# A change to a kernel

A Trainium2 kernel in raw Bass. Each change is traced through the code before it is run; then its result is given, and at the end why.

## The inputs

The reference program's inputs, by name, type and shape:

~~~text
x: float32 [4, 512, 512]
ctx_512: float32 [4, 512, 128]
L0_xattn_W_k: float32 [128, 128]
L0_xattn_b_k: float32 [128]
L0_xattn_ln_gamma: float32 [512]
L0_xattn_ln_beta: float32 [512]
L0_ffn_Wg: float32 [8, 512]
L0_ffn_W1: float32 [8, 352, 512]
L0_ffn_W2: float32 [8, 352, 512]
L0_ffn_W3: float32 [8, 512, 352]
~~~

## The kernel

This version passes the check below. Parts that the changes do not touch are left out, as marked.

~~~python
from contextlib import ExitStack
import numpy as np
import concourse.bass as bass
from concourse import mybir
ALU = mybir.AluOpType
ACT = mybir.ActivationFunctionType
F32, F16, BF16, I32, U32 = mybir.dt.float32, mybir.dt.float16, mybir.dt.bfloat16, mybir.dt.int32, mybir.dt.uint32
AX = mybir.AxisListType
P = 128
B, N, D = 4, 512, 512
C = 128
E, H = 8, 352
T = B * N
TPB = N // P
G = T // P
DC = D // P
HCH = [(0, 128), (128, 128), (256, 96)]
HC = len(HCH)
TOPK = 2
NT = (TOPK * T + E * (P - 1)) // P
NQ = NT + 1
ROW = D + 4
XEPS, SEPS = 1e-5, 1e-6
NTHR = T // P
W12N, W3N = DC * 2 * H, HC * D
WH = W12N // 2
EARLY = 2
XAHEAD = 8
FIRST = -3
W3_ORDER = (4, 5, 6, 7, 0, 1, 2, 3)
W3_LOAD_SLOT = (11, 12, 13, 14, 14, 15, 15, 16)
WARM_GATHER = 36
WARM_ROWS = 10
WARM_DRAIN = 6
WARM_SLOT = 4
WARM_LATE = 12
WARM_START = 55
PART = (0, G - TPB, G)
GROUPS = ((0, 4), (4, 4), (8, 4), (12, 2), (14, 2))
NG = len(GROUPS)
NSCALE = 2.0 ** 10
WSCALE = 2.0 ** 15
def wait(eng, sem, value):
    if isinstance(value, int) and value <= 0:
        return
    eng.wait_ge(sem, value)
def build(nc, x, xT, ctxT, wkT, bk, gamma, beta, wgT, w12, w3, out):
    ctx = ExitStack()
    with ctx:
        def sb(name, shape, dt=F32):
            return ctx.enter_context(nc.sbuf_tensor(name, shape, dt))
        def sem(name):
            return ctx.enter_context(nc.semaphore(name))
        bank = [ctx.enter_context(nc.psum_tensor(f"bank{i}", [P, 512], F32)) for i in range(8)]
        n_table = nc.dram_tensor("n_table", [T, ROW], F32, kind="Internal").ap()
# ... lines 56 to 60 left out
        xT_s = stage[:, 0:DC * N]
# ... lines 62 to 86 left out
        iota = sb("iota", [P, P])
        thr = sb("thr", [P, NTHR])
        tok1 = sb("tok1", [P, G])
# ... lines 90 to 149 left out
        qstart = sb("qstart", [P, 1])
        sel = sb("sel", [P, NQ], F16)
        tabT = sb("tabT", [P, P], F16)
        posi = sb("posi", [P, G * TOPK], I32)
        qi = sb("qi", [P, G * TOPK], I32)
        ri = sb("ri", [P, G * TOPK], I32)
        qf = sb("qf", [P, G * TOPK], F16)
        rf = sb("rf", [P, G * TOPK], F16)
        steps8 = sb("steps8", [P, P, TPB * TOPK], F16)
        tok16 = sb("tok16", [P, G, TOPK], F16)
        tfree = sb("tfree", [P, 2 * NQ])
        gidx = sb("gidx", [P, NQ], U32)
        sidx = sb("sidx", [P, NQ], U32)
        ecol = sb("ecol", [P, NQ])
        ecoli = sb("ecoli", [P, NQ], I32)
        COLS = TPB * TOPK
        oh_r = xT_s[:, 0:P * COLS].bitcast(F16).rearrange("p (a r c) -> p a r c", r=P, c=COLS)
        oh_c = xT_s[:, P * COLS:2 * P * COLS].bitcast(F16).rearrange("p (a r c) -> p a r c", r=P, c=COLS)
        cmp_t = beta_s[:, 0:NQ * E].rearrange("p (t e) -> p t e", e=E)
        zrow = prod_s
        w3junk = [Wp[:, 0:W3N].bitcast(BF16), L_s[:, :, :].rearrange("p a n -> p (a n)")[:, 0:W3N // 2].bitcast(BF16)]
        ng = [ng_s[:, k, :] for k in range(3)]
        nTm = [v[:, :].bitcast(F16) for v in (kvg_s, kv_s)]
        act_a = [L_s[:, k, 0:H] for k in range(2)]
# ... lines 174 to 204 left out
        s_dl, s_ed, s_wd, s_w1, s_w2, s_wi = [sem(n) for n in ("s_dl", "s_ed", "s_wd", "s_w1", "s_w2", "s_wi")]
        s_bn, s_mv, s_va, s_al, s_S, s_T, s_L, s_E, s_ei, s_x1 = [
            sem(n) for n in ("s_bn", "s_mv", "s_va", "s_al", "s_S", "s_T", "s_L", "s_E", "s_ei", "s_x1")]
        s_xn, s_sq, s_vd, s_vr, s_rs, s_n, s_nTp, s_nT, s_nTv, s_scp, s_top, s_ti = [
            sem(n) for n in ("s_xn", "s_sq", "s_vd", "s_vr", "s_rs", "s_n", "s_nTp", "s_nT", "s_nTv", "s_scp", "s_top", "s_ti")]
        s_r = sem("s_r")
        s_oh, s_cs, s_rank, s_cntp, s_pick, s_pos, s_rq, s_rqf, s_ohp, s_ohr, s_ohc, s_tab, s_sel, s_tabT, s_gp, s_et, s_eoff, s_esp, s_jcol = [
            sem(n) for n in ("s_oh", "s_cs", "s_rank", "s_cntp", "s_pick", "s_pos", "s_rq", "s_rqf", "s_ohp", "s_ohr", "s_ohc", "s_tab",
                             "s_sel", "s_tabT", "s_gp", "s_et", "s_eoff", "s_esp", "s_jcol")]
        s_idx, s_ohn = sem("s_idx"), sem("s_ohn")
        s_ng = [sem(f"s_ng{i}") for i in range(3)]
        s_mTp, s_mT, s_ml, s_ap, s_a, s_bp, s_h, s_hTp, s_hT, s_hl, s_yp, s_y, s_ws, s_wm = [
            sem(n) for n in ("s_mTp", "s_mT", "s_ml", "s_ap", "s_a", "s_bp", "s_h", "s_hTp", "s_hT", "s_hl", "s_yp", "s_y", "s_ws", "s_wm")]
        s_sct = sem("s_sct")
        NCONST = 21
        def hold(eng, site, *waits):
# ... lines 221 to 228 left out
        def real(b):
            return 0 <= b < B
        def row(g):
            return 0 <= g < G
        def batch_at(s, i, ahead):
            b = (s - i) // TPB + ahead
            return b if (s - i) % TPB == 0 and real(b) else None
        def by_vector(g):
            return g % 2 == 1 and g < G - TPB
        def turned_ready(eng, g):
            if by_vector(g):
                eng.wait_ge(s_nTv, sum(by_vector(i) for i in range(g + 1)))
            elif g >= 0:
                eng.wait_ge(s_nT, sum(not by_vector(i) for i in range(g + 1)))
        def score_bank(g):
            return bank[2 + g % 3] if g > G - TPB else bank[7]
        def ring_free(eng, q):
            eng.wait_ge(s_eoff, 3)
            eng.wait_ge(s_op, B)
            wait(eng, s_tab, min(q - 1, 2))
        def ybank(t):
            return bank[7] if t % 2 else bank[4]
        block = ctx.enter_context(nc.Block())
        @block.sync
        def _(eng):
# ... lines 254 to 258 left out
            def load_xT(b):
                eng.wait_ge(s_op, b)
                eng.dma_start(xT_s, xT[bass.ds(b, 1)].rearrange("a p n -> p (a n)")).then_inc(s_xT, 16)
            def load_w12(e):
                eng.dma_start(wst[e], w12[e]).then_inc(s_w[e], 16)
            for dst, src in ((ctx_s[:, 0:N], ctxT[:, 0:N]), (wk_s[:, :], wkT)):
                eng.dma_start(dst, src).then_inc(s_key, 16)
            eng.dma_start(bk_s[:, :], bk).then_inc(s_bk, 16)
            eng.dma_start(xT_s, xT[0]).then_inc(s_xT, 16)
            eng.dma_start(gam_s[:, :], gamma.to_broadcast([P, N])).then_inc(s_gam, 16)
            load_x(0)
            load_w12(0)
# ... lines 271 to 280 left out
            def slot(s):
                g = s + XAHEAD
                if TPB < g < G:
                    if g >= G - TPB:
                        eng.wait_ge(s_kvp, g - (G - TPB) + 1)
                    load_x(g)
                if s % 2 == 0 and 2 <= s // 2 + 3 < E:
                    load_w12(s // 2 + 3)
                b = batch_at(s, 0, 2)
                if b is not None:
                    load_xT(b)
                if row(s - 1):
                    g = s - 1
                    eng.wait_ge(s_x1, g + 1)
                    eng.dma_start(orows[bass.ds(g, 1)].rearrange("a p d -> (a p) d"), x_s[g]).then_inc(s_xl[g], 16)
                    eng.wait_ge(s_n, g + 1)
                    eng.dma_start(nrows[bass.ds(g, 1), :, 0:D].rearrange("a p d -> (a p) d"), n_t[g % 4]).then_inc(s_stn[g % 4], 16)
# ... lines 298 to 378 left out
            def slot(s):
                b = batch_at(s, 3, -2)
                if b is not None:
                    router_gap(b)
                if row(s + 1):
                    scale(s + 1)
                b = batch_at(s, 0, 1)
                if b is not None:
                    gamma_keys(b)
                if row(s - 2):
                    norm(s - 2)
                if s == 13:
                    eng.wait_ge(s_mp, B)
                    eng.memset(zrow[:, :], 0.0).then_inc(s_zr, 1)
                if s == 14:
                    weight_root()
# ... lines 395 to 428 left out
        def _(eng):
            eng.wait_ge(s_const, 5)
            eng.activation(spare_a[:, 0:1], half[:, :], ACT.Exp)
            def kv_evac(b):
                eng.wait_ge(s_kvp, b + 1)
                wait(eng, s_kvg, b)
                wait(eng, s_kneg, b)
                eng.activation(kv_s[:, :], bank[0][:, :], ACT.Identity, bias=bk_s[:, 0:1], accum_out=ksum[:, 0:1]).then_inc(s_kv, 1)
            def kvj_evac(b):
                eng.wait_ge(s_kvjp, b + 1)
                wait(eng, s_op, b)
                wait(eng, s_Gp, b)
                eng.activation(kvj_s[:, :, :].rearrange("p a n -> p (a n)"), bank[1][:, :], ACT.Copy).then_inc(s_kvj, 1)
            def o_evac(b):
                eng.wait_ge(s_op, b + 1)
                wait(eng, s_S, TPB * b)
                wait(eng, s_prod, b)
                eng.activation(oT_s[:, :], bank[1][:, :], ACT.Copy).then_inc(s_o, 1)
            def scaled(g):
                k = g % 2
                eng.wait_ge(s_S, g + 1)
                eng.wait_ge(s_al, g + 1)
                wait(eng, s_x1, g - 1)
                eng.activation(L_s[:, k, :], bank[2 + g % 3][:, :], ACT.Copy, scale=alpha[:, k:k + 1]).then_inc(s_T, 1)
            def turned(g):
                eng.wait_ge(s_nTp, g + 1)
                eng.wait_ge(s_scp, g + 1)
                eng.activation(nT_s[:, g % 2, :], bank[6][:, :], ACT.Copy).then_inc(s_nT, 1)
            def weigh(g):
                k = g % 2
                eng.wait_ge(s_L, g + 1)
                wait(eng, s_ei, g - 1)
                eng.activation(L_s[:, k, :], L_s[:, k, :], ACT.Exp, scale=-1.0, bias=lmin[:, k:k + 1],
                               accum_out=esum[:, k:k + 1]).then_inc(s_E, 1)
            def spread(g):
                k = g % 2
                eng.wait_ge(s_xn, g + 1)
                wait(eng, s_vd, g - 1)
                wait(eng, s_sq, g)
                eng.activation(junk[:, :], x_s[g], ACT.Square, bias=xneg[:, k:k + 1],
                               accum_out=ssq[:, k:k + 1]).then_inc(s_sq, 1)
            def slot(s):
                weight_loads(s)
                if row(s - 4) and not by_vector(s - 4):
                    turned(s - 4)
                if row(s + 1):
                    scaled(s + 1)
                if (s + 2) % 2 == 0 and 0 <= (s + 2) // 2 < E:
                    squares((s + 2) // 2)
                b = batch_at(s, 2, 2)
                if b is not None:
                    kv_evac(b)
                b = batch_at(s, 3, 2)
                if b is not None:
                    kvj_evac(b)
                if row(s - 1):
                    spread(s - 1)
                if row(s + 1):
                    weigh(s + 1)
                b = batch_at(s, 0, 1)
                if b is not None:
                    o_evac(b)
                if s in (14, 15):
                    w3_square(s - 14)
                if s == 15:
                    number(0)
                if s == 16:
                    number(1)
            def w3_square(k):
                e = W3_ORDER[k]
                eng.wait_ge(s_w3[e], 16)
                wait(eng, s_w3q, k)
                if k == 0:
                    eng.wait_ge(s_wq, E)
                if k > 1:
                    eng.wait_ge(s_x1, G)
                eng.activation(w3junk[k > 1], W3[:, e * W3N:(e + 1) * W3N], ACT.Square, accum_out=w3sq[:, e:e + 1]).then_inc(s_w3q, 1)
            def number(q):
                eng.wait_ge(s_ohp, q + 1)
                g0, m = GROUPS[q]
                a = g0 // TPB % 2
                for i in range(m):
                    cols = slice(i * TOPK, (i + 1) * TOPK)
                    eng.activation(oh_r[:, a, :, cols], oh_r[:, a, :, cols], ACT.Copy,
                                   scale=tok1[:, g0 + i:g0 + i + 1]).then_inc(s_ohn, 1)
            def router_exp(part):
                g0, g1 = PART[part], PART[part + 1]
                eng.wait_ge(s_dl, g1 // TPB)
                eng.activation(edl[:, g0:g1], dlt[:, g0:g1], ACT.Exp).then_inc(s_ed, 1)
            def squares(k):
                eng.wait_ge(s_w[k], 16)
                wait(eng, s_wq, k)
                eng.activation(wjunk, wst[k], ACT.Square, accum_out=wsq[:, k:k + 1]).then_inc(s_wq, 1)
            def w12_high(k, h):
                if k >= E:
                    return
                eng.wait_ge(s_wsc, 1)
                if k == 0:
                    eng.wait_ge(s_w3q, 2)
                wait(eng, s_lo, 2 * k - 1)
                eng.activation(Wp[:, 2 * k * W12N + h * WH:2 * k * W12N + (h + 1) * WH], wst[k][:, h * WH:(h + 1) * WH],
                               ACT.Copy, scale=wscale[:, k:k + 1]).then_inc(s_hi, 1)
            def weight_loads(n):
                for e in [e for e, at in zip(W3_ORDER, W3_LOAD_SLOT) if at == n]:
                    if e < TPB:
                        for g in range(e * W3N // D, (e + 1) * W3N // D):
                            eng.wait_ge(s_xl[g], 32)
                        eng.wait_ge(s_n, (e + 1) * W3N // D)
                    eng.dma_start(W3[:, e * W3N:(e + 1) * W3N], w3[e]).then_inc(s_w3[e], 16)
# ... lines 538 to 543 left out
            turned(G - 3)
            turned(G - 2)
            router_exp(0)
            turned(G - 1)
            w12_high(0, 0)
            w3_square(2)
            number(2)
            w12_high(0, 1)
            number(3)
            w3_square(3)
            router_exp(1)
            eng.activation(spare_a[:, 1:2], half[:, :], ACT.Silu)
            for k in range(4, E):
                w3_square(k)
            def mT_evac(t):
                if t < NT:
                    eng.wait_ge(s_mTp, t + 1)
                    wait(eng, s_bp, t - 1)
                    eng.activation(nTm[t % 2][:, 0:D], bank[5][:, :], ACT.Copy, scale=NSCALE).then_inc(s_mT, 1)
            def w3_high(t, e, c):
                if t < NT:
                    wait(eng, s_yp, t - 1)
                    eng.activation(w3p[t % 2][:, c * D:(c + 1) * D], W3[:, bass.ds(e * W3N + c * D, D)], ACT.Copy,
                                   scale=w3sc[:, bass.ds(e, 1)]).then_inc(s_w3h, 1)
            def tile(t):
                r, e = t % 2, None
                if t < NT:
                    e = eng.value_load(ecoli[0:1, t:t + 1], min_val=0, max_val=E - 1)
                    eng.wait_ge(s_ap, t + 1)
                    wait(eng, s_h, t - 1)
                    eng.activation(act_a[r], bank[r][:, 0:H], ACT.Silu, scale=winv[:, bass.ds(e, 1)]).then_inc(s_a, 1)
                if t > 0:
                    eng.wait_ge(s_hTp, t)
                    wait(eng, s_yp, t - 2)
                    eng.activation(hT[1 - r][:, 0, :], bank[6][:, 0:HC * P], ACT.Copy).then_inc(s_hT, 1)
                if t == 0:
                    mT_evac(1)
# ... lines 581 to 587 left out
                if t > 0:
                    eng.wait_ge(s_yp, t)
                    eng.wait_ge(s_wm, t)
                    wait(eng, s_sct, 16 * (t - 2))
                    eng.activation(ym[1 - r], ybank(t - 1)[:, :], ACT.Copy, scale=wm[:, 1 - r:2 - r]).then_inc(s_y, 1)
            eng.wait_ge(s_et, 1)
            eng.wait_ge(s_tab, NG)
            eng.wait_ge(s_winv, 2)
            for g in range(G - TPB, G):
                eng.wait_ge(s_xl[g], 32)
            mT_evac(0)
            w12_high(1, 0)
            w12_high(1, 1)
            eng.wait_ge(s_w3sc, 1)
            for t in range(NT + 1):
                tile(t)
        @block.vector
        def _(eng):
            def centre_keys(b):
                eng.wait_ge(s_kv, b + 1)
                eng.tensor_scalar(kneg[:, :], ksum[:, :], -1.0 / N, None, ALU.mult).then_inc(s_kneg, 1)
                eng.wait_ge(s_kneg, b + 1)
                eng.tensor_scalar(kv_s[:, :], kv_s[:, :], kneg[:, 0:1], None, ALU.add).then_inc(s_kvc, 1)
            def gram_copy(b):
                eng.wait_ge(s_Gp, b + 1)
                wait(eng, s_ogp, b)
                eng.tensor_scalar(G_s[:, :], bank[0][:, 0:C], 1.0 / N, None, ALU.mult).then_inc(s_G, 1)
            def square_in(b):
                eng.wait_ge(s_ogp, b + 1)
                eng.wait_ge(s_o, b + 1)
                wait(eng, s_mp, b)
                eng.tensor_tensor(prod_s[:, :], bank[0][:, :], oT_s[:, :], ALU.mult).then_inc(s_prod, 1)
            def mean_square(b):
                eng.wait_ge(s_mp, b + 1)
                eng.tensor_scalar(msq[:, :], bank[1][:, 0:TPB], N * SEPS * XEPS, None, ALU.add).then_inc(s_msq, 1)
            def x_stats(g):
                k = g % 2
                eng.wait_ge(s_xl[g], 16)
                eng.bn_stats(bn[:, k, :], x_s[g]).then_inc(s_bn, 1)
                hold(eng, 3, (s_bn, g + 1))
                eng.bn_aggr(mv[:, k, :], bn[:, k, :]).then_inc(s_mv, 1)
            def scale_in(g):
                b, i, k = g // TPB, g % TPB, g % 2
                eng.wait_ge(s_mv, g + 1)
                eng.wait_ge(s_msq, b + 1)
                wait(eng, s_al, g - 1)
                eng.tensor_scalar(va[:, k:k + 1], mv[:, k, 1:2], N * SEPS, msq[:, i:i + 1], ALU.mult, ALU.add).then_inc(s_va, 1)
            def classes(q):
                g0, m = GROUPS[q]
                i0 = g0 % TPB
                eng.wait_ge(s_ti, g0 + m + 1)
                eng.tensor_copy(wrow[:, g0:g0 + m, 2:4], topi[:, i0:i0 + m, 0:2]).then_inc(s_wi, 1)
                eng.wait_ge(s_wi, q + 1)
                eng.tensor_tensor(oh[:, g0:g0 + m, :, :], wrow[:, g0:g0 + m, 2:4, None].to_broadcast([P, m, TOPK, E]),
                                  iota[:, None, None, 0:E].to_broadcast([P, m, TOPK, E]), ALU.is_equal).then_inc(s_oh, 1)
            def class_sums(q):
                g0, m = GROUPS[q]
                eng.wait_ge(s_oh, q + 1)
                with nc.allow_low_precision(reason="whole numbers up to 8"):
                    eng.tensor_reduce(csum[:, q, :], oh[:, g0:g0 + m, :, :].rearrange("p g k e -> p e (g k)"), AX.X, ALU.add).then_inc(s_cs, 1)
            def places(q):
                g0, m = GROUPS[q]
                cols = slice(g0 * TOPK, (g0 + m) * TOPK)
                eng.wait_ge(s_rank, q + 1)
                wait(eng, s_pos, q)
                eng.tensor_tensor(pick[:, 0:m * TOPK, :].rearrange("p (g k) e -> p g k e", k=TOPK), oh[:, g0:g0 + m, :, :],
                                  bank[0][:, 0:m * E].rearrange("p (g e) -> p g e", e=E)[:, :, None, :].to_broadcast([P, m, TOPK, E]),
                                  ALU.mult).then_inc(s_pick, 1)
                eng.wait_ge(s_pick, q + 1)
                with nc.allow_low_precision(reason="whole numbers up to 16384"):
                    eng.tensor_reduce(posi[:, cols], pick[:, 0:m * TOPK, :], AX.X, ALU.add).then_inc(s_pos, 1)
                eng.wait_ge(s_pos, q + 1)
                eng.tensor_scalar(ri[:, cols], posi[:, cols], P - 1, None, ALU.bitwise_and).then_inc(s_rq, 1)
                eng.tensor_scalar(qi[:, cols], posi[:, cols], 7, None, ALU.arith_shift_right).then_inc(s_rq, 1)
                eng.wait_ge(s_rq, 2 * q + 1)
                eng.tensor_copy(rf[:, cols], ri[:, cols]).then_inc(s_rqf, 1)
                eng.wait_ge(s_rq, 2 * q + 2)
                eng.tensor_copy(qf[:, cols], qi[:, cols]).then_inc(s_rqf, 1)
            def columns(q):
                g0, m = GROUPS[q]
                i0, a = g0 % TPB * TOPK, g0 // TPB % 2
                ring_free(eng, q)
                cols, ring = slice(g0 * TOPK, (g0 + m) * TOPK), slice(i0, i0 + m * TOPK)
                shape = [P, P, m * TOPK]
                eng.wait_ge(s_rqf, 2 * q + 1)
                eng.tensor_tensor(oh_r[:, a, :, ring], steps8[:, :, ring], rf[:, None, cols].to_broadcast(shape), ALU.is_equal).then_inc(s_ohp, 1)
                eng.wait_ge(s_rqf, 2 * q + 2)
                eng.tensor_tensor(oh_c[:, a, :, ring], steps8[:, :, ring], qf[:, None, cols].to_broadcast(shape), ALU.is_equal).then_inc(s_ohc, 1)
                if q == NG - 1:
                    eng.wait_ge(s_ohp, q + 1)
                    eng.tensor_tensor(oh_r[:, a, :, ring], oh_r[:, a, :, ring],
                                      tok16[:, g0:g0 + m, :].rearrange("p g k -> p (g k)")[:, None, :].to_broadcast(shape), ALU.mult).then_inc(s_ohr, 1)
            def weight_sums():
                eng.wait_ge(s_wqp, 1)
                eng.tensor_tensor(wsum[:, :], bank[1][:, 0:E], guard[:, :], ALU.max).then_inc(s_wmax, 1)
            def weight_scale():
                eng.wait_ge(s_wrs, 1)
                eng.tensor_scalar(wscale[:, :], wrs[:, :], WSCALE, None, ALU.mult).then_inc(s_wsc, 1)
                eng.tensor_scalar(winvh[:, :], wrs[:, :], 2.0 ** 7 / (WSCALE * NSCALE), None, ALU.mult).then_inc(s_winv, 1)
                eng.reciprocal(wrec[:, :], wrs[:, :]).then_inc(s_wrec, 1)
                eng.wait_ge(s_wrec, 1)
                eng.tensor_scalar(winv[:, :], wrec[:, :], 1.0 / (WSCALE * NSCALE), None, ALU.mult).then_inc(s_winv, 1)
            def w12_low(k, h):
                if k >= E:
                    return
                eng.wait_ge(s_hi, 2 * k + h + 1)
                wait(eng, s_lo, 2 * k)
                cols = slice(h * WH, (h + 1) * WH)
                high = Wp[:, 2 * k * W12N:(2 * k + 1) * W12N]
                low = Wp[:, (2 * k + 1) * W12N:(2 * k + 2) * W12N]
                eng.scalar_tensor_tensor(low[:, cols], wst[k][:, cols], wscale[:, k:k + 1], high[:, cols],
                                         ALU.mult, ALU.subtract).then_inc(s_lo, 1)
            def least(g):
                k = g % 2
                hold(eng, 4, (s_T, g + 1), (s_E, g - 1))
                eng.tensor_tensor_reduce(L_s[:, k, :], L_s[:, k, :], beta_s[:, :], 1.0, 3.0e38, ALU.add, ALU.min,
                                         lmin[:, k:k + 1]).then_inc(s_L, 1)
            def residual(g):
# ... lines 706 to 713 left out
                eng.wait_ge(s_x1, g + 1)
                eng.tensor_scalar(xneg[:, k:k + 1], xsum[:, k:k + 1], -1.0 / D, None, ALU.mult).then_inc(s_xn, 1)
            def chosen(g):
                b, i = g // TPB, g % TPB
                eng.wait_ge(s_scp, g + 3)
                wait(eng, s_dl, b - 1)
                eng.max(top[:, g % (2 * TPB), :], score_bank(g)[:, 0:E]).then_inc(s_top, 1)
                eng.wait_ge(s_top, g + 1)
                eng.max_index(topi[:, i, :], top[:, g % (2 * TPB), :], score_bank(g)[:, 0:E]).then_inc(s_ti, 1)
            def turned(g):
                eng.wait_ge(s_nTp, g + 1)
                eng.wait_ge(s_scp, g + 1)
                eng.tensor_copy(nT_s[:, g % 2, :], bank[6][:, :]).then_inc(s_nTv, 1)
            def slot(s):
                if row(s):
                    scale_in(s)
                if row(s - 5) and by_vector(s - 5):
                    turned(s - 5)
                b = batch_at(s, 3, 1)
                if b is not None:
                    square_in(b)
                if row(s - 2):
                    residual(s - 2)
                if row(s + 2):
                    x_stats(s + 2)
                b = batch_at(s, 0, 1)
                if b is not None:
                    centre_keys(b)
                b = batch_at(s, 2, 1)
                if b:
                    gram_copy(b)
                if row(s - 6):
                    chosen(s - 6)
                if s == 14:
                    weight_sums()
                b = batch_at(s, 1, -2)
                if b is not None:
                    classes(b)
                    class_sums(b)
                if row(s):
                    least(s)
                if s == 12:
                    places(0)
                if s == 14:
                    columns(0)
                if s == 15:
                    places(1)
                if s == 16:
                    weight_scale()
                    columns(1)
                b = batch_at(s, 3, 1)
                if b is not None:
                    mean_square(b)
            eng.memset(spare_v[:, 12:13], 0.0).then_inc(s_scp, 1)
            eng.memset(spare_v[:, 13:14], 0.0).then_inc(s_scp, 1)
            eng.memset(spare_v[:, 15:16], 0.0).then_inc(s_ti, 1)
            eng.wait_ge(s_const, NCONST)
            eng.tensor_copy(steps8[:, :, :], iota[:, :, None].to_broadcast([P, P, TPB * TOPK])).then_inc(s_eoff, 1)
            eng.tensor_copy(tok16[:, :, :], tok1[:, :, None].to_broadcast([P, G, TOPK])).then_inc(s_eoff, 1)
            eng.tensor_copy(eoff[:, :, :], ecode[:, None, :].to_broadcast([P, TPB, E])).then_inc(s_eoff, 1)
            eng.tensor_tensor(espread[:, :], epart[:, :], ecode[:, :], ALU.subtract).then_inc(s_esp, 1)
            eng.wait_ge(s_esp, 1)
            eng.tensor_tensor_reduce(espread[:, :], espread[:, :], emask[:, :], 1.0, 0.0, ALU.mult, ALU.add, jcol[:, :]).then_inc(s_jcol, 1)
            centre_keys(0)
            eng.wait_ge(s_gam, 16)
            eng.tensor_scalar(gam_s[:, :], gam_s[:, :], -1.0, None, ALU.mult).then_inc(s_ngam, 1)
            gram_copy(0)
            eng.wait_ge(s_beta, 16)
            eng.tensor_scalar(beta_s[:, :], beta_s[:, :], -1.0, None, ALU.mult).then_inc(s_ngam, 1)
            for s in range(FIRST + 1, G + 2):
                slot(s)
            chosen(G - 4)
            chosen(G - 3)
            classes(3)
            class_sums(3)
            places(2)
            chosen(G - 2)
            columns(2)
            chosen(G - 1)
            classes(4)
            class_sums(4)
            places(3)
            columns(3)
            steps = [0]
            def then(ins):
                steps[0] += 1
                ins.then_inc(s_r, 1)
                eng.wait_ge(s_r, steps[0])
            places(NG - 1)
            columns(NG - 1)
            eng.wait_ge(s_cntp, 1)
            then(eng.tensor_tensor(cmp_n[:, :, :], bank[1][:, 0:E, None].to_broadcast([P, E, NTHR]),
                                   thr[:, None, :].to_broadcast([P, E, NTHR]), ALU.is_gt))
# ... lines 807 to 809 left out
            then(eng.tensor_tensor(start[:, :], tend[:, :], ntile[:, :], ALU.subtract))
            eng.wait_ge(s_jcol, 1)
            then(eng.tensor_tensor_reduce(espread[:, :], start[:, :], emask[:, :], 1.0, 0.0, ALU.mult, ALU.add, qstart[:, :]))
            eng.tensor_scalar(sel[:, :], iota[:, 0:NQ], jcol[:, 0:1], qstart[:, 0:1], ALU.subtract, ALU.is_equal).then_inc(s_sel, 1)
            eng.wait_ge(s_tab, NG)
            eng.tensor_copy(tabT[:, :], bank[5][:, 0:P]).then_inc(s_tabT, 1)
            eng.wait_ge(s_gp, 1)
            eng.tensor_scalar(gidx[:, :], bank[6][:, 0:NQ], -1.0, 0.0, ALU.add, ALU.max).then_inc(s_idx, 1)
            then(eng.tensor_scalar(tfree[:, 0:NQ], bank[6][:, 0:NQ], 0.0, dump1[:, 0:1], ALU.is_equal, ALU.mult))
            eng.scalar_tensor_tensor(sidx[:, :], bank[6][:, 0:NQ], -1.0, tfree[:, 0:NQ], ALU.add, ALU.add).then_inc(s_idx, 1)
            then(eng.tensor_tensor(cmp_t, iota[:, 0:NQ, None].to_broadcast([P, NQ, E]),
                                   tend[:, None, :].to_broadcast([P, NQ, E]), ALU.is_ge))
# ... lines 822 to 824 left out
            def w3_sums():
                eng.wait_ge(s_w3qp, 1)
                eng.tensor_tensor(w3sum[:, :], bank[4][:, 0:E], guard[:, :], ALU.max).then_inc(s_w3s, 1)
            def w3_scale():
                eng.wait_ge(s_w3r, 1)
                eng.tensor_scalar(w3sc[:, :], w3rs[:, :], WSCALE, None, ALU.mult).then_inc(s_w3sc, 1)
                eng.reciprocal(w3rec[:, :], w3rs[:, :]).then_inc(s_w3rec, 1)
                eng.wait_ge(s_winv, 2)
                eng.scalar_tensor_tensor(yinv[:, :], winv[:, :], 2.0 ** 28, winv[:, :], ALU.mult, ALU.mult).then_inc(s_yt, 1)
                eng.wait_ge(s_yt, 1)
                eng.wait_ge(s_w3rec, 1)
                eng.tensor_tensor(yinv[:, :], yinv[:, :], w3rec[:, :], ALU.mult).then_inc(s_yinv, 1)
# ... lines 837 to 841 left out
            def low_rows(t):
                if t < NT:
                    eng.wait_ge(s_mT, t + 1)
                    eng.scalar_tensor_tensor(nTm[t % 2][:, D:2 * D], bank[5][:, :], NSCALE, nTm[t % 2][:, 0:D], ALU.mult,
                                             ALU.subtract).then_inc(s_ml, 1)
            def tile(t):
                r = t % 2
                if t < NT:
# ... lines 850 to 852 left out
                    eng.tensor_scalar(wsel[:, :], ng[t % 3][:, D + 2:D + 4], ecol[:, t:t + 1], yinv[:, bass.ds(e, 1)],
                                      ALU.is_equal, ALU.mult).then_inc(s_ws, 1)
                    eng.wait_ge(s_ws, t + 1)
                    wait(eng, s_y, t - 1)
# ... lines 857 to 861 left out
                if t < NT:
# ... lines 863 to 867 left out
                    wait(eng, s_hTp, t - 1)
                    eng.scalar_tensor_tensor(hid[r], bank[2 + r][:, 0:H], winvh[:, bass.ds(e, 1)], act_a[r], ALU.mult, ALU.mult).then_inc(s_h, 1)
                    w12_low(t + EARLY, 0)
                    if t > 0:
                        low_rows(t + 1)
                    w3_low(t, e, 1)
                    w3_low(t, e, 2)
                    w12_low(t + EARLY, 1)
            eng.wait_ge(s_et, 1)
            w12_low(0, 0)
            low_rows(0)
            w12_low(0, 1)
            w3_sums()
            w12_low(1, 0)
            w3_scale()
            w12_low(1, 1)
            eng.wait_ge(s_yinv, 1)
            for t in range(NT + 1):
                tile(t)
        @block.tensor
        def _(eng):
            tabled = []
            wide = steps8[:, :, :].rearrange("p a c -> p (a c)")[:, 0:3 * P]
            def warm(moving, times, home=5):
                for _ in range(times):
                    eng.matmul(bank[home][:, P:P + moving.shape[-1]], ones16[:, :], moving, start=home != 5 or not tabled, stop=True,
                               skip_group_check=True)
            def rank(q):
                g0, m = GROUPS[q]
                eng.wait_ge(s_eoff, 3)
                eng.wait_ge(s_oh, q + 1)
                wait(eng, s_cs, q)
                eng.wait_ge(s_prod, B)
                wait(eng, s_pick, q)
                eng.matmul(bank[0][:, 0:m * E], ones16[:, :], eoff[:, 0:m, :].rearrange("p a e -> p (a e)"), start=True, stop=False)
                for a in range(m):
                    for earlier in range(q):
                        eng.matmul(bank[0][:, a * E:(a + 1) * E], ones16[:, :], csum[:, earlier, :], start=False, stop=False,
                                   skip_group_check=True)
                    for k in range(TOPK):
                        if a > 0:
                            eng.matmul(bank[0][:, a * E:m * E], ones16[:, :], oh[:, g0:g0 + m - a, k, :], start=False, stop=False,
                                       skip_group_check=True)
                for k in range(TOPK):
                    mm = eng.matmul(bank[0][:, 0:m * E], below[:, :], oh[:, g0:g0 + m, k, :], start=False, stop=(k == TOPK - 1))
                mm.then_inc(s_rank, 1)
            def counts():
                eng.wait_ge(s_wmax, 1)
                eng.wait_ge(s_cs, NG)
                for q in range(NG):
                    mm = eng.matmul(bank[1][:, 0:E], ones16[:, :], csum[:, q, :], start=(q == 0), stop=(q == NG - 1))
                mm.then_inc(s_cntp, 1)
            def table(q):
                g0, m = GROUPS[q]
                i0, a = g0 % TPB * TOPK, g0 // TPB % 2
                eng.wait_ge(s_ohc, q + 1)
                if q < NG - 1:
                    eng.wait_ge(s_ohn, g0 + m)
                else:
                    eng.wait_ge(s_ohr, 1)
                for c in range(m * TOPK):
                    mm = eng.matmul(bank[5][:, 0:P], oh_c[:, a, :, i0 + c], oh_r[:, a, :, i0 + c], start=(q == 0 and c == 0),
                                    stop=(q == NG - 1 and c == m * TOPK - 1), skip_group_check=True)
                tabled.append(q)
                mm.then_inc(s_tab, 1)
            def keys(b):
                wait(eng, s_prod, b)
                eng.matmul(bank[0][:, :], wk_s[:, :], ctx_s[:, bass.ds(b * N, N)], start=True, stop=True).then_inc(s_kvp, 1)
            def turn_keys(b):
                eng.wait_ge(s_kvc, b + 1)
                wait(eng, s_msq, b)
                for c in range(TPB):
                    mm = eng.transpose(bank[1][:, c * C:(c + 1) * C], kv_s[:, c * P:(c + 1) * P], ident[:, :])
                mm.then_inc(s_kvjp, 1)
            def gram(b):
                eng.wait_ge(s_kvj, b + 1)
                eng.wait_ge(s_kv, b + 1)
                for c in range(TPB):
                    mm = eng.matmul(bank[0][:, 0:C], kvj_s[:, c, :], kvj_s[:, c, :], start=(c == 0), stop=(c == TPB - 1))
                mm.then_inc(s_Gp, 1)
            def outs(b):
                eng.wait_ge(s_xT, 16 * (b + 1))
                eng.wait_ge(s_kvj, b + 1)
                for c in range(DC):
                    mm = eng.matmul(bank[1][:, :], kvj_s[:, c, :], xT_s[:, c * N:(c + 1) * N], start=(c == 0), stop=(c == DC - 1))
                mm.then_inc(s_op, 1)
            def gram_outs(b):
                eng.wait_ge(s_G, b + 1)
                eng.wait_ge(s_o, b + 1)
                eng.matmul(bank[0][:, :], G_s[:, :], oT_s[:, :], start=True, stop=True).then_inc(s_ogp, 1)
            def squares(b):
                eng.wait_ge(s_prod, b + 1)
                for i in range(TPB):
                    mm = eng.matmul(bank[1][:, i:i + 1], prod_s[:, i * P:(i + 1) * P], ones[:, 0:1], start=True, stop=True)
                mm.then_inc(s_mp, 1)
            def sims(g):
                b, i = g // TPB, g % TPB
                eng.wait_ge(s_o, b + 1)
                eng.wait_ge(s_kvg, b + 1)
                wait(eng, s_T, g - 2)
                eng.matmul(bank[2 + g % 3][:, :], oT_s[:, i * P:(i + 1) * P], kvg_s[:, :], start=True, stop=True).then_inc(s_S, 1)
            def turn_n(g):
                eng.wait_ge(s_n, g + 1)
                turned_ready(eng, g - 1)
                for c in range(DC):
                    mm = eng.transpose(bank[6][:, c * P:(c + 1) * P], n_t[g % 4][:, c * P:(c + 1) * P], ident[:, :])
                mm.then_inc(s_nTp, 1)
            def weight_norms():
                eng.wait_ge(s_msq, B)
                eng.wait_ge(s_wq, E)
                eng.matmul(bank[1][:, 0:E], ones[:, :], wsq[:, :], start=True, stop=True).then_inc(s_wqp, 1)
            def router(g):
                turned_ready(eng, g)
                if score_bank(g) is bank[7]:
                    eng.wait_ge(s_ti, g + 1)
                else:
                    eng.wait_ge(s_T, G)
                for c in range(DC):
                    mm = eng.matmul(score_bank(g)[:, 0:E], nT_s[:, g % 2, c * P:(c + 1) * P], wg_s[:, c, :], start=(c == 0), stop=(c == DC - 1))
                mm.then_inc(s_scp, 1)
            def slot(s):
                b = batch_at(s, 1, 1)
                if b:
                    gram(b)
                b = batch_at(s, 0, 1)
                if b is not None:
                    turn_keys(b)
                b = batch_at(s, 2, 2)
                if b is not None:
                    if b == 1:
                        squares(0)
                        eng.wait_ge(s_ctx1, 16)
                    if b == 2:
                        eng.wait_ge(s_cin, 16 * 2)
                    keys(b)
                if row(s - 5):
                    if s == 5:
                        eng.wait_ge(s_cin, 16 * 2)
                    router(s - 5)
                if s < 11:
                    warm(ones16[:, :], WARM_SLOT)
                else:
                    warm(wide, WARM_LATE)
                if s == 11:
                    rank(0)
                if s == 14:
                    rank(1)
                b = batch_at(s, 2, 1)
                if b:
                    squares(b)
                b = batch_at(s, 1, 1)
                if b is not None:
                    gram_outs(b)
                if row(s + 3):
                    sims(s + 3)
                b = batch_at(s, 0, 1)
                if b is not None:
                    outs(b)
                if row(s - 3):
                    turn_n(s - 3)
                if s == 13:
                    weight_norms()
            eng.wait_ge(s_const, 1)
            warm(ones16[:, :], WARM_START)
            eng.wait_ge(s_const, NCONST)
            eng.wait_ge(s_key, 16 * 2)
            keys(0)
            warm(ones16[:, :], 4 * WARM_SLOT)
            turn_keys(0)
# ... lines 1037 to 1039 left out
            for s in range(FIRST, G):
                slot(s)
            router(G - 5)
            warm(wide, WARM_DRAIN)
            turn_n(G - 3)
            router(G - 4)
            table(0)
            turn_n(G - 2)
            router(G - 3)
            rank(2)
            turn_n(G - 1)
            router(G - 2)
            rank(3)
            router(G - 1)
            table(1)
            rank(4)
            counts()
            table(2)
            table(3)
            warm(wide, WARM_DRAIN // 2)
            table(4)
            eng.wait_ge(s_sel, 1)
            eng.wait_ge(s_tabT, 1)
            eng.matmul(bank[6][:, 0:NQ], tabT[:, :], sel[:, :], start=True, stop=True).then_inc(s_gp, 1)
            warm(oh[:, :, :, :].rearrange("p g k e -> p (g k e)"), WARM_GATHER, 7)
            def turn_rows(t):
                if t < NT:
                    eng.wait_ge(s_ng[t % 3], 16 * (t // 3 + 1))
                    wait(eng, s_ml, t)
                    for c in range(DC):
                        mm = eng.transpose(bank[5][:, c * P:(c + 1) * P], ng[t % 3][:, c * P:(c + 1) * P], ident[:, :])
                    mm.then_inc(s_mTp, 1)
            def up(e, which, r):
                for c in range(DC):
# ... lines 1074 to 1120 left out
def kernel(x, ctx_512, L0_xattn_W_k, L0_xattn_b_k, L0_xattn_ln_gamma, L0_xattn_ln_beta, L0_ffn_Wg, L0_ffn_W1, L0_ffn_W2, L0_ffn_W3):
    import concourse.bacc as bacc
    from concourse.bass_utils import run_bass_kernel_spmd
    def chunks(a):
        return np.ascontiguousarray(a.reshape(-1, P, a.shape[-1]).transpose(1, 0, 2))
# ... lines 1126 to 1142 left out
    aps = [nc.dram_tensor(f"in_{k}", v.shape, F32, kind="ExternalInput").ap() for k, v in arrays.items()]
    out = nc.dram_tensor("out_0", [T + P, D], F32, kind="ExternalOutput").ap()
# ... lines 1145 to 1148 left out
~~~

## The check

Each version is built for the chip and then run in the instruction-level simulator with its race detector on. The run must end, and the outputs must be finite and agree with the reference within bounds. A version can fail by a data race, a semaphore race, a deadlock, NaN or inf, wrong values, a read of memory that it has not written, or a refusal by the build. The simulator fills memory that was never written with NaN and refuses most reads of bytes that still belong to an earlier tile.

## Change 1, to the kernel above

~~~diff
--- before.py
+++ after.py
@@ -33,7 +33,8 @@
 WARM_ROWS = 10
 WARM_DRAIN = 6
 WARM_SLOT = 4
-WARM_LATE = 12
+WARM_LATE = 8
+WARM_LAST = 12
 WARM_START = 55
 PART = (0, G - TPB, G)
 GROUPS = ((0, 4), (4, 4), (8, 4), (12, 2), (14, 2))
@@ -153,18 +154,17 @@
         posi = sb("posi", [P, G * TOPK], I32)
         qi = sb("qi", [P, G * TOPK], I32)
         ri = sb("ri", [P, G * TOPK], I32)
-        qf = sb("qf", [P, G * TOPK], F16)
-        rf = sb("rf", [P, G * TOPK], F16)
-        steps8 = sb("steps8", [P, P, TPB * TOPK], F16)
-        tok16 = sb("tok16", [P, G, TOPK], F16)
+        qf = sb("qf", [P, G * TOPK])
+        rf = sb("rf", [P, G * TOPK])
+        ramp = sb("ramp", [P, 3, P], F16)
         tfree = sb("tfree", [P, 2 * NQ])
         gidx = sb("gidx", [P, NQ], U32)
         sidx = sb("sidx", [P, NQ], U32)
         ecol = sb("ecol", [P, NQ])
         ecoli = sb("ecoli", [P, NQ], I32)
         COLS = TPB * TOPK
-        oh_r = xT_s[:, 0:P * COLS].bitcast(F16).rearrange("p (a r c) -> p a r c", r=P, c=COLS)
-        oh_c = xT_s[:, P * COLS:2 * P * COLS].bitcast(F16).rearrange("p (a r c) -> p a r c", r=P, c=COLS)
+        oh_r = xT_s[:, 0:P * COLS].bitcast(F16).rearrange("p (a c r) -> p a c r", c=COLS, r=P)
+        oh_c = xT_s[:, P * COLS:2 * P * COLS].bitcast(F16).rearrange("p (a c r) -> p a c r", c=COLS, r=P)
         cmp_t = beta_s[:, 0:NQ * E].rearrange("p (t e) -> p t e", e=E)
         zrow = prod_s
         w3junk = [Wp[:, 0:W3N].bitcast(BF16), L_s[:, :, :].rearrange("p a n -> p (a n)")[:, 0:W3N // 2].bitcast(BF16)]
@@ -208,10 +208,10 @@
         s_xn, s_sq, s_vd, s_vr, s_rs, s_n, s_nTp, s_nT, s_nTv, s_scp, s_top, s_ti = [
             sem(n) for n in ("s_xn", "s_sq", "s_vd", "s_vr", "s_rs", "s_n", "s_nTp", "s_nT", "s_nTv", "s_scp", "s_top", "s_ti")]
         s_r = sem("s_r")
-        s_oh, s_cs, s_rank, s_cntp, s_pick, s_pos, s_rq, s_rqf, s_ohp, s_ohr, s_ohc, s_tab, s_sel, s_tabT, s_gp, s_et, s_eoff, s_esp, s_jcol = [
-            sem(n) for n in ("s_oh", "s_cs", "s_rank", "s_cntp", "s_pick", "s_pos", "s_rq", "s_rqf", "s_ohp", "s_ohr", "s_ohc", "s_tab",
+        s_oh, s_cs, s_rank, s_cntp, s_pick, s_pos, s_rq, s_rqf, s_ohr, s_ohc, s_tab, s_sel, s_tabT, s_gp, s_et, s_eoff, s_esp, s_jcol = [
+            sem(n) for n in ("s_oh", "s_cs", "s_rank", "s_cntp", "s_pick", "s_pos", "s_rq", "s_rqf", "s_ohr", "s_ohc", "s_tab",
                              "s_sel", "s_tabT", "s_gp", "s_et", "s_eoff", "s_esp", "s_jcol")]
-        s_idx, s_ohn = sem("s_idx"), sem("s_ohn")
+        s_idx = sem("s_idx")
         s_ng = [sem(f"s_ng{i}") for i in range(3)]
         s_mTp, s_mT, s_ml, s_ap, s_a, s_bp, s_h, s_hTp, s_hT, s_hl, s_yp, s_y, s_ws, s_wm = [
             sem(n) for n in ("s_mTp", "s_mT", "s_ml", "s_ap", "s_a", "s_bp", "s_h", "s_hTp", "s_hT", "s_hl", "s_yp", "s_y", "s_ws", "s_wm")]
@@ -243,7 +243,7 @@
         def score_bank(g):
             return bank[2 + g % 3] if g > G - TPB else bank[7]
         def ring_free(eng, q):
-            eng.wait_ge(s_eoff, 3)
+            eng.wait_ge(s_eoff, 2)
             eng.wait_ge(s_op, B)
             wait(eng, s_tab, min(q - 1, 2))
         def ybank(t):
@@ -469,31 +469,27 @@
                                accum_out=ssq[:, k:k + 1]).then_inc(s_sq, 1)
             def slot(s):
                 weight_loads(s)
+                if row(s + 1):
+                    scaled(s + 1)
                 if row(s - 4) and not by_vector(s - 4):
                     turned(s - 4)
-                if row(s + 1):
-                    scaled(s + 1)
                 if (s + 2) % 2 == 0 and 0 <= (s + 2) // 2 < E:
                     squares((s + 2) // 2)
                 b = batch_at(s, 2, 2)
                 if b is not None:
                     kv_evac(b)
-                b = batch_at(s, 3, 2)
-                if b is not None:
-                    kvj_evac(b)
                 if row(s - 1):
                     spread(s - 1)
                 if row(s + 1):
                     weigh(s + 1)
+                b = batch_at(s, 3, 2)
+                if b is not None:
+                    kvj_evac(b)
                 b = batch_at(s, 0, 1)
                 if b is not None:
                     o_evac(b)
                 if s in (14, 15):
                     w3_square(s - 14)
-                if s == 15:
-                    number(0)
-                if s == 16:
-                    number(1)
             def w3_square(k):
                 e = W3_ORDER[k]
                 eng.wait_ge(s_w3[e], 16)
@@ -503,14 +499,6 @@
                 if k > 1:
                     eng.wait_ge(s_x1, G)
                 eng.activation(w3junk[k > 1], W3[:, e * W3N:(e + 1) * W3N], ACT.Square, accum_out=w3sq[:, e:e + 1]).then_inc(s_w3q, 1)
-            def number(q):
-                eng.wait_ge(s_ohp, q + 1)
-                g0, m = GROUPS[q]
-                a = g0 // TPB % 2
-                for i in range(m):
-                    cols = slice(i * TOPK, (i + 1) * TOPK)
-                    eng.activation(oh_r[:, a, :, cols], oh_r[:, a, :, cols], ACT.Copy,
-                                   scale=tok1[:, g0 + i:g0 + i + 1]).then_inc(s_ohn, 1)
             def router_exp(part):
                 g0, g1 = PART[part], PART[part + 1]
                 eng.wait_ge(s_dl, g1 // TPB)
@@ -547,9 +535,7 @@
             turned(G - 1)
             w12_high(0, 0)
             w3_square(2)
-            number(2)
             w12_high(0, 1)
-            number(3)
             w3_square(3)
             router_exp(1)
             eng.activation(spare_a[:, 1:2], half[:, :], ACT.Silu)
@@ -595,8 +581,8 @@
             eng.wait_ge(s_winv, 2)
             for g in range(G - TPB, G):
                 eng.wait_ge(s_xl[g], 32)
+            w12_high(1, 0)
             mT_evac(0)
-            w12_high(1, 0)
             w12_high(1, 1)
             eng.wait_ge(s_w3sc, 1)
             for t in range(NT + 1):
@@ -667,16 +653,12 @@
                 g0, m = GROUPS[q]
                 i0, a = g0 % TPB * TOPK, g0 // TPB % 2
                 ring_free(eng, q)
-                cols, ring = slice(g0 * TOPK, (g0 + m) * TOPK), slice(i0, i0 + m * TOPK)
-                shape = [P, P, m * TOPK]
-                eng.wait_ge(s_rqf, 2 * q + 1)
-                eng.tensor_tensor(oh_r[:, a, :, ring], steps8[:, :, ring], rf[:, None, cols].to_broadcast(shape), ALU.is_equal).then_inc(s_ohp, 1)
                 eng.wait_ge(s_rqf, 2 * q + 2)
-                eng.tensor_tensor(oh_c[:, a, :, ring], steps8[:, :, ring], qf[:, None, cols].to_broadcast(shape), ALU.is_equal).then_inc(s_ohc, 1)
-                if q == NG - 1:
-                    eng.wait_ge(s_ohp, q + 1)
-                    eng.tensor_tensor(oh_r[:, a, :, ring], oh_r[:, a, :, ring],
-                                      tok16[:, g0:g0 + m, :].rearrange("p g k -> p (g k)")[:, None, :].to_broadcast(shape), ALU.mult).then_inc(s_ohr, 1)
+                for c in range(m * TOPK):
+                    n, g = g0 * TOPK + c, g0 + c // TOPK
+                    eng.tensor_scalar(oh_r[:, a, i0 + c, :], ramp[:, 0, :], rf[:, n:n + 1], tok1[:, g:g + 1],
+                                      ALU.is_equal, ALU.mult).then_inc(s_ohr, 1)
+                    eng.tensor_scalar(oh_c[:, a, i0 + c, :], ramp[:, 0, :], qf[:, n:n + 1], None, ALU.is_equal).then_inc(s_ohc, 1)
             def weight_sums():
                 eng.wait_ge(s_wqp, 1)
                 eng.tensor_tensor(wsum[:, :], bank[1][:, 0:E], guard[:, :], ALU.max).then_inc(s_wmax, 1)
@@ -727,21 +709,21 @@
             def slot(s):
                 if row(s):
                     scale_in(s)
-                if row(s - 5) and by_vector(s - 5):
-                    turned(s - 5)
                 b = batch_at(s, 3, 1)
                 if b is not None:
                     square_in(b)
                 if row(s - 2):
                     residual(s - 2)
+                b = batch_at(s, 0, 1)
+                if b is not None:
+                    centre_keys(b)
                 if row(s + 2):
                     x_stats(s + 2)
-                b = batch_at(s, 0, 1)
-                if b is not None:
-                    centre_keys(b)
                 b = batch_at(s, 2, 1)
                 if b:
                     gram_copy(b)
+                if row(s - 5) and by_vector(s - 5):
+                    turned(s - 5)
                 if row(s - 6):
                     chosen(s - 6)
                 if s == 14:
@@ -768,8 +750,7 @@
             eng.memset(spare_v[:, 13:14], 0.0).then_inc(s_scp, 1)
             eng.memset(spare_v[:, 15:16], 0.0).then_inc(s_ti, 1)
             eng.wait_ge(s_const, NCONST)
-            eng.tensor_copy(steps8[:, :, :], iota[:, :, None].to_broadcast([P, P, TPB * TOPK])).then_inc(s_eoff, 1)
-            eng.tensor_copy(tok16[:, :, :], tok1[:, :, None].to_broadcast([P, G, TOPK])).then_inc(s_eoff, 1)
+            eng.tensor_copy(ramp[:, :, :], iota[:, None, :].to_broadcast([P, 3, P])).then_inc(s_eoff, 1)
             eng.tensor_copy(eoff[:, :, :], ecode[:, None, :].to_broadcast([P, TPB, E])).then_inc(s_eoff, 1)
             eng.tensor_tensor(espread[:, :], epart[:, :], ecode[:, :], ALU.subtract).then_inc(s_esp, 1)
             eng.wait_ge(s_esp, 1)
@@ -783,16 +764,16 @@
             for s in range(FIRST + 1, G + 2):
                 slot(s)
             chosen(G - 4)
+            places(2)
             chosen(G - 3)
             classes(3)
             class_sums(3)
-            places(2)
+            columns(2)
             chosen(G - 2)
-            columns(2)
+            places(3)
             chosen(G - 1)
             classes(4)
             class_sums(4)
-            places(3)
             columns(3)
             steps = [0]
             def then(ins):
@@ -875,8 +856,8 @@
                     w12_low(t + EARLY, 1)
             eng.wait_ge(s_et, 1)
             w12_low(0, 0)
+            w12_low(0, 1)
             low_rows(0)
-            w12_low(0, 1)
             w3_sums()
             w12_low(1, 0)
             w3_scale()
@@ -887,14 +868,14 @@
         @block.tensor
         def _(eng):
             tabled = []
-            wide = steps8[:, :, :].rearrange("p a c -> p (a c)")[:, 0:3 * P]
+            wide = ramp[:, :, :].rearrange("p a c -> p (a c)")
             def warm(moving, times, home=5):
                 for _ in range(times):
                     eng.matmul(bank[home][:, P:P + moving.shape[-1]], ones16[:, :], moving, start=home != 5 or not tabled, stop=True,
                                skip_group_check=True)
             def rank(q):
                 g0, m = GROUPS[q]
-                eng.wait_ge(s_eoff, 3)
+                eng.wait_ge(s_eoff, 2)
                 eng.wait_ge(s_oh, q + 1)
                 wait(eng, s_cs, q)
                 eng.wait_ge(s_prod, B)
@@ -920,13 +901,10 @@
             def table(q):
                 g0, m = GROUPS[q]
                 i0, a = g0 % TPB * TOPK, g0 // TPB % 2
-                eng.wait_ge(s_ohc, q + 1)
-                if q < NG - 1:
-                    eng.wait_ge(s_ohn, g0 + m)
-                else:
-                    eng.wait_ge(s_ohr, 1)
                 for c in range(m * TOPK):
-                    mm = eng.matmul(bank[5][:, 0:P], oh_c[:, a, :, i0 + c], oh_r[:, a, :, i0 + c], start=(q == 0 and c == 0),
+                    eng.wait_ge(s_ohr, g0 * TOPK + c + 1)
+                    eng.wait_ge(s_ohc, g0 * TOPK + c + 1)
+                    mm = eng.matmul(bank[5][:, 0:P], oh_c[:, a, i0 + c, :], oh_r[:, a, i0 + c, :], start=(q == 0 and c == 0),
                                     stop=(q == NG - 1 and c == m * TOPK - 1), skip_group_check=True)
                 tabled.append(q)
                 mm.then_inc(s_tab, 1)
@@ -989,9 +967,6 @@
                 b = batch_at(s, 1, 1)
                 if b:
                     gram(b)
-                b = batch_at(s, 0, 1)
-                if b is not None:
-                    turn_keys(b)
                 b = batch_at(s, 2, 2)
                 if b is not None:
                     if b == 1:
@@ -1007,7 +982,7 @@
                 if s < 11:
                     warm(ones16[:, :], WARM_SLOT)
                 else:
-                    warm(wide, WARM_LATE)
+                    warm(wide, WARM_LATE if s < 14 else WARM_LAST)
                 if s == 11:
                     rank(0)
                 if s == 14:
@@ -1015,18 +990,22 @@
                 b = batch_at(s, 2, 1)
                 if b:
                     squares(b)
-                b = batch_at(s, 1, 1)
-                if b is not None:
-                    gram_outs(b)
                 if row(s + 3):
                     sims(s + 3)
                 b = batch_at(s, 0, 1)
                 if b is not None:
-                    outs(b)
+                    turn_keys(b)
                 if row(s - 3):
                     turn_n(s - 3)
+                if b is not None:
+                    outs(b)
+                b = batch_at(s, 1, 1)
+                if b is not None:
+                    gram_outs(b)
                 if s == 13:
                     weight_norms()
+                if s == 15:
+                    table(0)
             eng.wait_ge(s_const, 1)
             warm(ones16[:, :], WARM_START)
             eng.wait_ge(s_const, NCONST)
@@ -1043,18 +1022,18 @@
             warm(wide, WARM_DRAIN)
             turn_n(G - 3)
             router(G - 4)
-            table(0)
+            warm(wide, WARM_DRAIN)
             turn_n(G - 2)
+            rank(2)
             router(G - 3)
-            rank(2)
             turn_n(G - 1)
             router(G - 2)
+            table(1)
             rank(3)
             router(G - 1)
-            table(1)
+            table(2)
             rank(4)
             counts()
-            table(2)
             table(3)
             warm(wide, WARM_DRAIN // 2)
             table(4)
~~~

### Trace

1. The diff in order.
 - `WARM_LATE` 12→8, new `WARM_LAST`: count of dummy matmuls into bank 5.
 - `qf`, `rf` become F32; `steps8`, `tok16` go; `ramp` [P,3,P] F16 comes; `oh_r`, `oh_c` become (a c r).
 - `s_ohp`, `s_ohn` go; `ring_free` and `rank` wait `s_eoff` 2.
 - Scalar slot: `scaled` before `turned`, `kvj_evac` after `weigh`, `number` removed; `w12_high(1, 0)` before `mT_evac(0)`.
 - Vector: `columns` per column; `turned` and `centre_keys` moved; drain reordered; `w12_low(0, 1)` before `low_rows(0)`.
 - Tensor: `wide` is `ramp`; `table` waits per column; `turn_keys`, `outs`, `gram_outs` moved; `table(0)` at s=15; drain reordered.

2. Layout. `xT_s[:, 0:P * COLS]` is 1024 fp32, 2048 F16 elements, which is 2·8·128. Column (a,c) is now 128 contiguous elements, written and read under the same index. The two F16 views stay in their own halves. `ramp` takes 768 bytes against the 2048 of `steps8`, so space shrinks.

3. Operands. `tensor_scalar(oh_r…, ramp[:, 0, :], rf[:, n:n+1], tok1[:, g:g+1], is_equal, mult)`: both pointer scalars are F32, satisfying the Trainium skill's vector-engine page, which wants two [P,1] scalars to share a dtype. Ramp values 0..127 and token numbers to 2048 are exact in F16. For q=3, c=3: n=27, g=12+1=13; the old code paired n//2 with the same g. `tok1` is covered by `eng.wait_ge(s_const, NCONST)` ahead of everything.

4. Does a wait outlive its increments? `s_eoff` now receives two increments, from ramp and eoff, and both waits printed ask 2. `s_ohr` and `s_ohc` get 8,8,8,4,4 = 32. `table` waits `g0*TOPK+c+1`: 1..8 for q=0, 17..24 for q=2, 29..32 for q=4. The numbers match, one engine increments, in order. The printed users of `s_ohp` and `s_ohn` are all removed.

5. Same-engine reads. `columns` waits `s_rqf` 2q+2, both conversions, before using pointers. `ramp` is covered by `ring_free`. `warm(wide)` first runs at tensor s=11; the tensor queue has by then waited for `s_kvc` of batch 3, incremented by a vector instruction later in the queue than the ramp copy. Vector is strict FIFO and flushes between ops per the skill.

6. Ring reuse. q=2 reuses a=0 and waits `s_tab` 1; q=3 reuses a=1 columns 0..3 and waits 2; q=4 uses a=1 columns 4..7 and waits min(3,2)=2, that is table(1). Each covers the last reader. `s_op >= 4` covers the last read of xT_s.

7. Bank 5. `table(0)` now runs in slot 15, after that slot's warm. Does a later warm clear its bits? `start=home != 5 or not tabled` is False once `tabled` holds 0, including both `WARM_DRAIN` calls. The PSUM page says a first-flag matmul clears the bank's bits; none follows in bank 5 before `table(4)`. Warm writes columns 128..511, the table 0..127. The sums survive.

8. Tensor slot order, slot 0. `sims(3)` waits `s_T` 1, from scalar slot -1 `scaled(0)`, ahead of `kvj_evac(1)`. `weigh(0)`, now before it, needs `least(0)` in vector slot 0, behind `centre_keys(1)`, which needs `s_kv` 2 from scalar slot -2. Then `turn_keys(1)`, `kvj_evac(1)`, `outs(1)`, `o_evac(1)`. No cycle.

9. Slot 8, where more meets. Scalar slot 7: `scaled(8)` needs `s_x1` 7, `residual(6)` of vector slot 8; `weigh(8)` needs `least(8)`, after `turned(3)` and `chosen(2)`. `turned(3)` needs `turn_n(3)` (tensor slot 6) and `s_scp` 4; `chosen(2)` needs `s_scp` 5, router(2) of slot 7. None needs `kvj_evac(3)`. Tensor slot 8: router(3) waits `s_nTv` 2 and `s_ti` 4, both given before `least(8)`; sims(11) waits `s_T` 9; then `turn_keys(3)` releases `kvj_evac(3)`. `turn_n(5)` needs scalar `turned(4)` in slot 8, behind `scaled(9)`, which needs `s_x1` 8 from vector slot 9; that slot is reached without `outs(3)`. Open.

10. Slots 5 and 9: could `turn_n` ahead of `gram_outs` lock against vector? `turn_n(2)` waits `s_nTv` 1, vector `turned(1)` in slot 6, now after `gram_copy(2)`. That copy waits `s_Gp` 3, the first item of tensor slot 5, and `s_ogp` 2, from slot 1. It passes, `turned(1)` runs, then `gram_outs(2)` gets `s_G` 3. Slot 9 repeats this with `turned(5)`, `s_Gp` 4 and `s_ogp` 3. Before slot 0, `sims(0)` ahead of `gram_outs(0)` needs only `s_o` and `s_kvg`. gamma_keys, residual, norm and scale are partly left out and are not judged.

11. Bank reuse after the moves. `turn_keys(b)` overwrites bank 1 only after `s_msq` b, so after squares(b-1) was read; `outs` waits `s_kvj`. `keys(3)` in slot 6 waits `s_prod` 3, behind gram_outs(2)'s last reader. `load_xT(3)` waits `s_op` 3, delayed but independent of later sync stores, since `turn_n(1)` needs no store.

12. Slot 15 and `table(0)`. Columns(0) sits in vector slot 14, whose waits are router(8) and weight_norms of tensor 13, and scaled(14). Tensor slot 15 `turn_n(12)` waits vector `turned(11)` in slot 16, needing `s_nTp` 12 and `s_scp` 12 from tensor 14. `places(1)` needs rank(1), issued mid slot 14. Nothing waits for `table(0)` earlier.

13. Drain. Tensor: router(12), turn_n(14), rank(2), router(13), turn_n(15), router(14), table(1), rank(3), router(15), table(2), rank(4), counts, table(3). Vector: chosen(12) at `s_scp` 15; places(2) at rank 3, with `s_oh` 3 from slot 17; chosen(13); classes(3) at `s_ti` 15; columns(2) with `s_tab` 1; chosen(14) before table(1); places(3) after rank(3), whose `s_oh` 4 and `s_pick` 3 are given; chosen(15) at `s_scp` 18; classes(4); columns(3) with `s_tab` 2; places(4) with rank(4). Rank overwrites bank 0 only after `s_pick` q. Each wait is met.

14. Weights. `w12_high(1, 0)` waits `s_lo` 1, from vector `w12_low(0, 0)`, which needs only `s_et` and `s_hi` 1. `low_rows(0)` waits `s_mT` 1, given after that high half. `w12_low(1, 0)` waits `s_hi` 3. This chain is acyclic.

15. Weighing. No printed line gives a fault. The riskiest new access is `table(0)` accumulating in bank 5 beside later warm matmuls, closed by `start=home != 5 or not tabled`; next is the ring reuse, closed by `wait(eng, s_tab, min(q - 1, 2))`. The remaining doubt is in the left-out helpers. The forecast is a pass.

Verdict before the run: it passes the check (chance of passing: 88 in 100).

### Result

The version passed the check. It also gave the right result on a Trainium2 chip.

## Why change 1 passed

A near version deadlocked:

~~~text
DeadlockException: Deadlock detected!
simulate(): machine quiescent with 14 timeline(s) still parked — deadlock:
  Core 0: DVE waits for PE, PE waits for DVE.
  Core 0: DVE is stuck at I-3654 (TensorTensor, kernel.py:664): s_wqp (Sem142) is 0 and must be >= 1. PE I-6583 (Matmult, kernel.py:956) would add 1, but comes 5 instructions after I-6577, where PE is stuck.
  Core 0: PE is stuck at I-6577 (Matmult, kernel.py:951): s_nTv (Sem207) is 4 and must be >= 5. DVE I-3657 (TensorCopy, kernel.py:708) would add 1, but comes 2 instructions after I-3654, where DVE is stuck; 1 more instruction would add to it.
[cut]
~~~

From that version to this one:

~~~diff
--- before.py
+++ after.py
@@ -723,4 +723,6 @@
                 if b:
                     gram_copy(b)
+                if row(s - 5) and by_vector(s - 5):
+                    turned(s - 5)
                 if row(s - 6):
                     chosen(s - 6)
@@ -731,6 +733,4 @@
                     classes(b)
                     class_sums(b)
-                if row(s - 5) and by_vector(s - 5):
-                    turned(s - 5)
                 if row(s):
                     least(s)
~~~

The place that could most easily have broken is where `turned(s - 5)` sits in vector slot 14. There it is `turned(9)`, the fifth vector turn, since `by_vector` holds for rows 1, 3, 5, 7, 9 and 11.

Tensor slot 13 issues `turn_n(10)` ahead of `weight_norms()`. `turn_n(10)` calls `turned_ready(eng, 9)`, which needs `s_nTv` 5. Only after it does `weight_norms()` raise `s_wqp`. `weight_sums()` in vector slot 14 waits for `s_wqp` 1, so `turned(9)` must be issued before it.

This version does so: the `turned` lines follow `gram_copy(b)` and stand ahead of `if s == 14:`. `turned(9)` itself needs `s_nTp` 10 from `turn_n(9)` and `s_scp` 10 from `router(7)`, both in tensor slot 12.

The near version put the same two lines after `class_sums(b)`. Its message shows the loop: DVE stuck at I-3654 on `s_wqp`, PE stuck at I-6577 with `s_nTv` 4 against 5, and the releasing TensorCopy I-3657 behind I-3654.

The deciding rule comes from the code and is confirmed by the message: an increment queued behind a wait cannot release what that wait depends on.

The trace in hindsight. The forecast was right. The slot walks of steps 8 to 13 carried the forecast, but they missed the decisive pair. Step 12 lists slot 14's waits as "router(8) and weight_norms of tensor 13, and scaled(14)". It never sets `turned(9)` against `turn_n(10)`, which precedes `weight_norms()`. Steps 9 and 10 examined the moved `turned` only at rows 1, 3 and 5.

Recounted and sound are 32 column increments, `s_scp` 15 and 18, and `s_ti` 15. Step 10 left `gamma_keys`, `residual`, `norm` and `scale` unjudged. The pass settles that doubt for the simulated run, and the chip's right result was reported separately.

To carry over. When a block that increments a semaphore moves within an unrolled slot, check it against every wait in that slot, including one-off ones such as `if s == 14:`, and ask whether the engine that releases that wait first needs the moved increment.
